# A change to a kernel

A Trainium2 kernel in raw Bass. Each change is traced through the code before it is run; then its result is given, and at the end why.

## The inputs

From the reference program:

~~~python
kernel_name = 'mk_flamingo_gated_d2_seqx_r4_d26c5f'
~~~

The reference program's inputs, by name, type and shape:

~~~text
x: float32 [1, 2048, 256]
ctx_1024: float32 [1, 1601, 256]
mask_BxS2_bk0: bool [1, 1601]
g_xattn: float32 [2]
g_ffn: float32 [2]
L0_xattn_g1: float32 [256]
L0_xattn_b1: float32 [256]
L0_xattn_g2: float32 [256]
L0_xattn_b2: float32 [256]
L0_xattn_Wq: float32 [256, 1024]
L0_xattn_Wkv: float32 [256, 2048]
L0_xattn_Wout: float32 [1024, 256]
L0_ffn_router_w: float32 [256, 8]
L0_ffn_router_b: float32 [8]
L0_ffn_W1: float32 [8, 256, 128]
L0_ffn_b1: float32 [8, 128]
L0_ffn_W2: float32 [8, 128, 256]
L0_ffn_b2: float32 [8, 256]
L1_xattn_Wq: float32 [256, 256]
L1_xattn_bq: float32 [256]
L1_xattn_Wk: float32 [256, 256]
L1_xattn_bk: float32 [256]
L1_xattn_Wv: float32 [256, 256]
L1_xattn_bv: float32 [256]
L1_xattn_Wo: float32 [256, 256]
L1_xattn_bo: float32 [256]
L1_ffn_w_gate: float32 [1024, 256]
L1_ffn_w_up: float32 [1024, 256]
L1_ffn_w_down: float32 [256, 1024]
~~~

## The kernel

This version passes the check below. Parts that the changes do not touch are left out, as marked.

~~~python
import concourse.bass as bass
from concourse import mybir
from contextlib import ExitStack
FP32 = mybir.dt.float32
FP16 = mybir.dt.float16
BF16 = mybir.dt.bfloat16
ALU = mybir.AluOpType
ACT = mybir.ActivationFunctionType
AX = mybir.AxisListType
P = 128
D = 256
DC = D // P
# ... lines 13 to 18 left out
QB = 512
NU = TOK // QB
HALF = P // 2
EPS = 1e-5
WSCALE = 16.0
# ... lines 24 to 50 left out
def allocate(nc, ctx):
    m = Memory()
    def sb(name, shape, dt=FP32):
        return ctx.enter_context(nc.sbuf_tensor(name, shape, dt))
# ... lines 55 to 60 left out
    m.tg = sb("tanh_gates", [P, 4])
    m.slot = [ctx.enter_context(nc.psum_tensor(f"slot{n}", [P, 1024], FP32)) for n in range(2)]
    m.bank = [ctx.enter_context(nc.psum_tensor(f"bank{n}", [P, 512], FP32)) for n in range(2)]
    m.wide = ctx.enter_context(nc.psum_tensor("wide", [P, 1024], FP32))
    return m
def stage_setup(nc, m, x_in, gates_in, rows, ctx_in):
    with Semaphores(nc, "setup") as sem, ExitStack() as ctx:
# ... lines 68 to 91 left out
        def _(act):
            act.wait_ge(gates_sem, 16)
            nc.scalar.activation(m.tg[:, :], gates[:, :], ACT.Tanh)
def stage_norm(nc, m, tag, src, nt, hi=None, lo=None, norms=1, affine=None, rows=None, ahead_of_use=(), context=None):
    groups = [list(range(a, min(a + 4, nt))) for a in range(0, nt, 4)] if rows is None else []
    with Semaphores(nc, tag) as sem, ExitStack() as ctx:
        def sb(name, shape, dt=FP32):
            return ctx.enter_context(nc.sbuf_tensor(f"{tag}_{name}", shape, dt))
# ... lines 100 to 139 left out
        def _(dve):
# ... lines 141 to 147 left out
            nc.vector.reciprocal(rstd[:, :], std[:, :]).then_inc(rstd_done, 1)
            dve.wait_ge(rstd_done, 1)
            dve.wait_ge(aggregated, nt)
            if norms == 2:
                nc.vector.tensor_tensor(var2[:, :], mv[:, :, 1], rstd[:, :], ALU.mult).then_inc(rstd_done, 1)
                dve.wait_ge(rstd_done, 2)
                nc.vector.tensor_tensor(var2[:, :], var2[:, :], rstd[:, :], ALU.mult).then_inc(var2_done, 1)
                dve.wait_ge(std_done, 2)
                nc.vector.reciprocal(var2[:, :], std[:, :]).then_inc(rstd_done, 1)
                dve.wait_ge(rstd_done, 3)
                nc.vector.tensor_tensor(rstd[:, :], rstd[:, :], var2[:, :], ALU.mult).then_inc(rstd_done, 1)
                dve.wait_ge(rstd_done, 4)
            for t in range(nt):
                nc.vector.tensor_scalar(xn[:, t, :], src[:, t, :], mv[:, t, 0:1], rstd[:, t:t + 1],
                                        ALU.subtract, ALU.mult).then_inc(normed, 1)
# ... lines 163 to 171 left out
        def _(act):
# ... lines 173 to 180 left out
            for g, tiles in enumerate(groups):
                w = len(tiles) * P
                for c in range(DC):
                    n = g * DC + c
                    act.wait_ge(turned, n + 1)
                    if affine is None:
                        nc.scalar.activation(hi[:, c, g * 512:g * 512 + w], m.slot[n % 2][:, 0:w], ACT.Copy).then_inc(hi_done, 1)
# ... lines 188 to 190 left out
                    nc.scalar.activation(y[:, n % 2, 0:w], m.slot[n % 2][:, 0:w], ACT.Identity,
                                         bias=gb[:, 1, c:c + 1], scale=gb[:, 0, c:c + 1]).then_inc(y_ready, 1)
                    act.wait_ge(y_ready, n + 1)
                    nc.scalar.activation(hi[:, c, g * 512:g * 512 + w], y[:, n % 2, 0:w], ACT.Copy).then_inc(hi_done, 1)
# ... lines 195 to 206 left out
class Latent:
    def __init__(self):
# ... lines 209 to 211 left out
        self.q_scale, self.gate = 0.125, 0
        self.ring = 6
        self.units = self.groups * NU
        self.steps = self.units * self.nt
        self.blocks = QB // P
        self.full = 7
        self.lead = self.nt + 4
        self.kchunks = [(a, 512) for a in range(0, NX * P, 512)] + [(NX * P + a, min(512, CTXP - a)) for a in range(0, CTXP, 512)]
        self.nx = NX * P // 512
        self.tail_at, self.tail = 1536, CTX - 1536
        self.vgroups = [list(range(a, min(a + 4, self.nt))) for a in range(0, self.nt, 4)]
# ... lines 223 to 231 stand in the diff
    NT, NL, R, S = a.nt, a.nl, a.ring, a.steps
    assert a.nkq == 12 and a.nv == 8 and len(a.turns) == a.kq_turns + a.v_turns
    with Semaphores(nc, "a0") as sem, ExitStack() as ctx:
        def sb(name, shape, dt=FP32):
            return ctx.enter_context(nc.sbuf_tensor(f"a0_{name}", shape, dt))
        w_st = sb("w_staged", [P, 3 * DC * P])
        w_hi, w_lo = sb("w_hi", [P, 3 * DC * P], FP16), sb("w_lo", [P, 3 * DC * P], FP16)
        w16, wscale = sb("w_scaled", [P, 3 * DC * P]), sb("w_scale", [P, 1])
        wo = [sb(f"wo{n}", [P, D]) for n in range(2)]
        kh = [sb(f"k_hi{n}", [P, a.keys], FP16) for n in range(2)]
        kl = [sb(f"k_lo{n}", [P, a.keys], FP16) for n in range(2)]
        qh = [sb(f"q_hi{n}", [P, TOK], FP16) for n in range(2)]
        ql = [sb(f"q_lo{n}", [P, TOK], FP16) for n in range(2)]
        val = [sb(f"val{n}", [P, NT, P]) for n in range(2)]
        prob = sb("prob", [P, R, 2 * QB])
        acc_v, acc_p = sb("acc_v", [P, 2, 2 * QB]), sb("acc_p", [P, 2, 2 * QB])
        shift = [sb(f"shift{n}", [P, a.blocks, P], FP16) for n in range(2)]
        ones16, ones = sb("ones16", [P, P], FP16), sb("ones", [P, HALF])
# ... lines 250 to 256 stand in the diff
        mbias = sb("mask_bias", [P, NT])
        pairs = m.wide[:, :].rearrange("p (h n) -> p h n", h=2)
        av, side = m.bank
        w_loaded, w_scaled, w_split, wo_loaded = sem("w_loaded"), sem("w_scaled"), sem("w_split"), sem("wo_loaded")
        wscale_set, mask_loaded, zeroed, prep = sem("wscale_set"), sem("mask_loaded"), sem("zeroed"), sem("prep")
        proj_done, hi_done, lo_done = sem("proj_done"), sem("hi_done"), sem("lo_done")
        masks_ready, zeroed_rows, replaced, v_done = sem("masks_ready"), sem("zeroed_rows"), sem("replaced"), sem("v_done")
        scores_ready, probs_ready, av_done = sem("scores_ready"), sem("probs_ready"), sem("av_done")
        max_ready, max_used = sem("max_ready"), sem("max_used")
# ... lines 266 to 272 stand in the diff
            return a.turns.index((u, t)) if (u, t) in a.turns else None
        def kq(g, c):
            return 12 * g + c + 1
        def vals(g, v):
            return 8 * g + v + 1
        order = [("proj", 0, i) for i in range(a.kq_turns + a.v_turns)]
        for w in range(a.units):
            for t in range(NT):
                order.append(("scores", w, t))
                i = proj_turn(w % NU, t)
                if i is not None and w // NU + 1 < a.groups:
                    order.append(("proj", w // NU + 1, i))
# ... lines 285 to 292 left out
        def half(what, z):
            return m.slot[slot_of[what]][:, z * QB:(z + 1) * QB]
        def key_chunk(c):
            return c if c < a.nx else c - NU if c >= a.nx + NU else None
        def chunk(g, c):
            n = key_chunk(c)
            if n is not None:
                at, w = a.kchunks[n]
                return kh[g % 2][:, at:at + w], kl[g % 2][:, at:at + w], w
            at = (c - a.nx) * QB
            return qh[g % 2][:, at:at + QB], ql[g % 2][:, at:at + QB], QB
        @block.sync
        def _(sp):
# ... lines 306 to 309 left out
            for g in range(1, a.groups):
                sp.wait_ge(w_split, g)
                sp.dma_start(w_st[:, :], w_in[g, :, :]).then_inc(w_loaded, 16)
                if g >= 2:
                    sp.wait_ge(out_ready, 2 * NU * (g - 1))
# ... lines 315 to 317 left out
        def _(pool):
            def split(g):
                scale = wscale[:, 0:1].broadcast_to([P, 3 * DC * P])
# ... lines 321 to 323 left out
                nc.gpsimd.tensor_tensor(w_hi[:, :], w_st[:, :], scale, ALU.mult)
                nc.gpsimd.tensor_tensor(w16[:, :], w_st[:, :], scale, ALU.mult).then_inc(w_scaled, 1)
                pool.wait_ge(w_scaled, g + 1)
                nc.gpsimd.tensor_tensor(w_lo[:, :], w16[:, :], w_hi[:, :], ALU.subtract).then_inc(w_split, 1)
            def add(w, t):
# ... lines 329 to 332 left out
                    pool.wait_ge(den_ready, w - 1)
                pool.wait_ge(probs_ready, k + 1)
                acc = acc_p[:, w % 2, :]
                before = acc
                if n == 0:
                    before = prob[:, (w * NT + a.pool_tiles[0]) % R, :]
                else:
                    pool.wait_ge(added_p, adds_p * w + n)
                nc.gpsimd.tensor_tensor(acc, before, prob[:, k % R, :], ALU.add).then_inc(added_p, 1)
            def add_up(w):
                pool.wait_ge(added_v, adds_v * (w + 1))
# ... lines 344 to 361 stand in the diff
            nc.gpsimd.memset(neg_max[:, :, :], 0.0)
            nc.gpsimd.memset(ones16[:, :], 1.0)
            nc.gpsimd.memset(ones[:, :], 1.0).then_inc(zeroed, 1)
            for w in range(a.units):
                g, u = divmod(w, NU)
                for t in range(NT):
                    if u == 0 and t == 4 and g + 1 < a.groups:
# ... lines 369 to 385 stand in the diff
                what = ("proj", g, i)
                for z in range(2):
                    act.wait_ge(proj_done, 20 * g + 2 * i + z + 1)
                    if i < a.kq_turns:
                        c = 2 * i + z
                        hi, _, w = chunk(g, c)
                        scale = (a.q_scale if key_chunk(c) is None else 1.0) / WSCALE
                        nc.scalar.activation(hi, half(what, z)[:, 0:w], ACT.Copy, scale=scale).then_inc(hi_done, 1)
                    else:
                        tiles = a.vgroups[2 * (i - a.kq_turns) + z]
                        dst = val[g % 2][:, tiles[0]:tiles[-1] + 1, :].rearrange("p t c -> p (t c)")
                        nc.scalar.activation(dst, half(what, z)[:, 0:len(tiles) * P], ACT.Copy, scale=1.0 / WSCALE).then_inc(v_done, 1)
            def take_raw(w):
                act.wait_ge(av_done, (w + 1) * NT)
# ... lines 400 to 410 stand in the diff
                if k >= R:
                    act.wait_ge(av_done, k - R + 1)
                    v, s = divmod(k - R, NT)
                    if s in a.pool_tiles:
                        act.wait_ge(added_p, adds_p * v + max(a.pool_tiles.index(s), 1))
                    else:
                        act.wait_ge(added_v, adds_v * v + max(a.dve_tiles.index(s), 1))
                slot = m.slot[slot_of["scores", w, t]]
                nc.scalar.activation(prob[:, k % R, :], slot[:, :], ACT.Exp, bias=mbias[:, t:t + 1]).then_inc(probs_ready, 1)
            for i in range(a.kq_turns + a.v_turns):
                project(0, i)
            act.wait_ge(prep, 1)
            for w in range(a.units):
                g, u = divmod(w, NU)
# ... lines 425 to 440 stand in the diff
                what = ("proj", g, i)
                for z in range(2):
                    c = 2 * i + z
                    hi, lo, w = chunk(g, c)
                    scale = (a.q_scale if key_chunk(c) is None else 1.0) / WSCALE
                    dve.wait_ge(hi_done, kq(g, c))
                    nc.vector.scalar_tensor_tensor(lo, half(what, z)[:, 0:w], scale, hi, ALU.mult, ALU.subtract).then_inc(lo_done, 1)
            def pair(n):
                w, i = divmod(n, NT)
                dve.wait_ge(max_ready, n + 1)
                if i == 0 and w >= 2:
# ... lines 452 to 465 left out
            def shift_of(w):
                dve.wait_ge(turned, w + 1)
                rows = side[:, 0:P].rearrange("p (o q) -> p o q", o=1).broadcast_to([P, a.blocks, P])
                mine = pick[:, :].rearrange("p (j o) -> p j o", o=1).broadcast_to([P, a.blocks, P])
                nc.vector.tensor_tensor(shift[w % 2][:, :, :], rows, mine, ALU.mult).then_inc(shift_ready, 1)
            def add(w, t):
                n, k = a.dve_tiles.index(t) - 1, w * NT + t
                if n < 0:
                    return
                if n == 0 and w >= 2:
                    dve.wait_ge(total_ready, w - 1)
                dve.wait_ge(probs_ready, k + 1)
                acc = acc_v[:, w % 2, :]
                before = acc
                if n == 0:
                    before = prob[:, (w * NT + a.dve_tiles[0]) % R, :]
                else:
                    dve.wait_ge(added_v, adds_v * w + n)
                nc.vector.tensor_tensor(acc, before, prob[:, k % R, :], ALU.add).then_inc(added_v, 1)
# ... lines 485 to 496 stand in the diff
            dve.wait_ge(masks_ready, 1)
            parts = [(x, ct, c) for x, ct in ((m.xh, m.ch), (m.xl, m.cl)) for c in range(DC)]
            for x, ct, c in parts:
                nc.vector.tensor_tensor(ct[:, c, :], ct[:, c, :], valid[:, :], ALU.mult).then_inc(zeroed_rows, 1)
            for n, (x, ct, c) in enumerate(parts):
                dve.wait_ge(zeroed_rows, n + 1)
                nc.vector.scalar_tensor_tensor(ct[:, c, :], hidden[:, :], x[:, c, 0:1], ct[:, c, :], ALU.mult, ALU.add).then_inc(replaced, 1)
            nc.vector.memset(mbias[:, 0:NL], 0.0)
            nc.vector.tensor_tensor(pick[:, :], m.ident[:, 0:a.blocks], m.ident[:, HALF:HALF + a.blocks], ALU.add)
            nc.vector.tensor_scalar(mbias[:, NL:NT], mcol_u8[:, :], -1.0, -MASKED, ALU.add, ALU.mult).then_inc(prep, 1)
            dve.wait_ge(prep, 1)
# ... lines 508 to 511 left out
                if n == NT - 1:
                    max_of(0)
            shift_of(0)
            for w in range(a.units):
                g, u = divmod(w, NU)
                for t in range(NT):
                    n = w * NT + t + a.lead
                    if n < S:
                        pair(n)
                    if t == a.last_pair and w + 1 < a.units:
                        max_of(w + 1)
                    if t == a.turn_at and w + 1 < a.units:
# ... lines 524 to 529 stand in the diff
                        add(w - 1, t + NT - 2)
                    i = proj_turn(u, t)
                    if i is not None and i < a.kq_turns and g + 1 < a.groups:
                        project(g + 1, i)
            for t in range(NT, NT + 2):
                if t - 2 in a.dve_tiles:
# ... lines 536 to 541 stand in the diff
                at = (what * DC + c) * P
                return part[:, at:at + P]
            def free_slot(what):
                n = order.index(what) if what[0] == "proj" else place[what]
                if n >= 2:
                    pe.wait_ge(*freed(n - 2))
            def project(g, i):
                what = ("proj", g, i)
                free_slot(what)
                pe.wait_ge(w_split, g + 1)
                for z in range(2):
                    out = half(what, z)
                    if i < a.kq_turns:
                        c = 2 * i + z
                        key = key_chunk(c) is not None
                        at, w = a.kchunks[key_chunk(c)] if key else ((c - a.nx) * QB, QB)
                        tokens = at < NL * P
# ... lines 559 to 561 left out
                        at -= 0 if tokens else NL * P
                        for q, (wt, lo) in enumerate([(w_hi, 0), (w_hi, 1), (w_lo, 0)]):
                            for d in range(DC):
                                ins = nc.tensor.matmul(out[:, 0:w], weights(wt, 1 if key else 0, d), src[lo][:, d, at:at + w],
                                                       start=(q == 0 and d == 0), stop=(q == 2 and d == DC - 1))
                    else:
                        for b, t in enumerate(a.vgroups[2 * (i - a.kq_turns) + z]):
                            src = (m.xh, m.xl) if t < NL else (m.ch, m.cl)
                            at = (t if t < NL else t - NL) * P
                            for q, (wt, lo) in enumerate([(w_hi, 0), (w_hi, 1), (w_lo, 0)]):
                                for d in range(DC):
                                    ins = nc.tensor.matmul(out[:, b * P:(b + 1) * P], src[lo][:, d, at:at + P], weights(wt, 2, d),
                                                           start=(q == 0 and d == 0), stop=(q == 2 and d == DC - 1))
                    ins.then_inc(proj_done, 1)
            def pair(n):
# ... lines 577 to 583 left out
                for j in blocks:
                    q0 = u * QB + j * P
# ... lines 586 to 594 left out
            def scores(w, t):
# ... lines 596 to 603 left out
                ks, qs = slice(t * P, (t + 1) * P), slice(u * QB, (u + 1) * QB)
# ... lines 605 to 613 left out
            def values(w, t):
                g, u = divmod(w, NU)
                k = w * NT + t
                if t == 0:
                    if u == 0:
                        pe.wait_ge(v_done, vals(g, a.nv - 1))
                    if w:
                        pe.wait_ge(raw_ready, w)
                pe.wait_ge(probs_ready, k + 1)
                for h in range(2):
                    r = slice(h * HALF, (h + 1) * HALF)
                    ins = nc.tensor.matmul(av[r, :], val[g % 2][:, t, r], prob[:, k % R, h * QB:(h + 1) * QB],
                                           start=(t == 0), stop=(t == NT - 1), tile_position=(0, h * HALF))
                ins.then_inc(av_done, 1)
            def sums(w):
                pe.wait_ge(total_ready, w + 1)
                for h in range(2):
                    ins = nc.tensor.matmul(side[h * HALF:(h + 1) * HALF, :], ones[:, :], acc_p[:, w % 2, h * QB:(h + 1) * QB],
                                           start=True, stop=True, tile_position=(0, h * HALF))
                ins.then_inc(den_ready, 1)
            def outputs(w, z):
                g = w // NU
                if z == 0:
# ... lines 637 to 643 stand in the diff
                ins.then_inc(out_ready, 1)
# ... lines 645 to 651 stand in the diff
                project(0, i)
            for n in range(a.lead):
                if n == NT:
                    turn(0)
                pair(n)
                if n % 6 == 5 and n // 6 < a.v_turns:
                    project(0, a.kq_turns + n // 6)
            pe.wait_ge(prep, 1)
            for w in range(a.units):
                g, u = divmod(w, NU)
                for t in range(NT):
# ... lines 663 to 677 left out
                    if w and t == a.sums_at:
                        sums(w - 1)
                    for z in range(2):
                        if w and t == a.out_at[z]:
                            outputs(w - 1, z)
                    if t == a.turn_at and w + 1 < a.units:
# ... lines 684 to 687 left out
            last = a.units - 1
# ... lines 689 to 693 left out
class Attention:
    def __init__(self, name, latents, head, heads, q_scale, biased, gate):
# ... lines 696 to 704 left out
        self.gate = gate
# ... lines 706 to 713 left out
        self.nblock = QB // self.qblock
# ... lines 715 to 721 left out
        self.dve_tiles = [t for t in range(self.nt) if t not in self.pool_tiles] if not self.stacked else []
        if self.stacked:
            self.raw_at, self.den_after, self.pieces, self.att_at, self.out_after = 3, 4, 4, 9, 12
        else:
            self.raw_at, self.den_after, self.pieces, self.att_at, self.out_after = 2, 4, 2, 8, 12
        self.turn_after, self.res_at = 2, self.out_after + 2
        assert NU == 4 and AHEAD == 2
def stage_attention(nc, m, a, w_in, wo_in, mask_in, bv_in=None, bo_in=None, ahead_of_use=()):
    NT, NL, KEYS = a.nt, a.nl, a.keys
    NK, NV = len(a.kchunks), len(a.vgroups)
# ... lines 732 to 738 left out
    with Semaphores(nc, a.name) as sem, ExitStack() as ctx:
        def sb(name, shape, dt=FP32):
            return ctx.enter_context(nc.sbuf_tensor(f"{a.name}_{name}", shape, dt))
# ... lines 742 to 746 left out
        def weights(half, what, c):
            at = (what * DC + c) * P
            return half[:, at:at + P]
# ... lines 750 to 761 left out
        prob = sb("prob", [P, RP, 2 * QB])
        if not a.stacked:
            acc_v, acc_p = sb("acc_v", [P, 2, 2 * QB]), sb("acc_p", [P, 2, 2 * QB])
# ... lines 765 to 767 left out
        rden = sb("rden", [P, QB])
        att = sb("att", [P, QB])
        gated = sb("gated", [P, 2 * QB])
# ... lines 771 to 792 left out
        raw_ready = sem("raw_ready")
        den_ready, inverted = sem("den_ready"), sem("inverted")
        att_ready, out_ready = sem("att_ready"), sem("out_ready")
        gated_ready, res_added = sem("gated_ready"), sem("res_added")
# ... lines 797 to 820 left out
        for u in range(NU):
            for t, z in sorted(room[u]):
                for _ in range(room[u][t, z]):
                    n = len(banks[u])
                    used = banks[u][-1] if n else 1
                    banks[u].append((used + 1) % (3 if t > a.den_after + a.pieces else 2) if used < 2 else 0)
# ... lines 827 to 829 left out
        def consumed(k, i):
# ... lines 831 to 833 left out
            return gated_ready, place(i, u)
# ... lines 835 to 841 left out
        def _(sp):
# ... lines 843 to 851 left out
            def lay_q(u, i):
                wait(sp, scores_ready, i * STEPS + (u + 1) * NS if i is not None else 0)
                c = slice(u * QB, (u + 1) * QB)
# ... lines 855 to 865 left out
            def lay_shift(i, u):
                sp.wait_ge(shift_ready, i * NU + u + 1)
                for h in range(G):
                    dst = q_op[h][-1][HALF:HALF + 1, u * QB:(u + 1) * QB].rearrange("o (j q) -> o j q", q=QW)
# ... lines 870 to 885 left out
            def group(i, last=False):
# ... lines 887 to 891 left out
                sp.wait_ge(out_ready, place(i, 0))
# ... lines 893 to 921 left out
        def _(pool):
            def split(n):
                scale = wscale[:, 0:1].broadcast_to([P, 3 * DC * P])
                pool.wait_ge(w_loaded, n * 16 + 16)
                nc.gpsimd.tensor_tensor(w_hi[:, :], w_st[:, 0:3 * DC * P], scale, ALU.mult)
                if a.biased:
                    nc.gpsimd.tensor_tensor(qk_bias[:, :], w_st[:, 3 * DC * P:], bscale[:, :], ALU.mult)
                nc.gpsimd.tensor_tensor(w16[:, :], w_st[:, 0:3 * DC * P], scale, ALU.mult).then_inc(split16, 1)
                pool.wait_ge(split16, n + 1)
                nc.gpsimd.tensor_tensor(w_lo[:, :], w16[:, :], w_hi[:, :], ALU.subtract).then_inc(w_split, 1)
            def divide(i, u):
                pool.wait_ge(raw_ready, place(i, u))
                pool.wait_ge(inverted, place(i, u))
                nc.gpsimd.tensor_tensor(att[:, :], att[:, :], rden[:, :], ALU.mult).then_inc(att_ready, 1)
            def residual(i, u):
                pool.wait_ge(gated_ready, place(i, u))
                pool.wait_ge(res_added, place(i, u))
                o = (u - 1) % NU
                xs = m.x[:, 4 * o:4 * o + 4, :].rearrange("p t d -> p (t d)")
                nc.gpsimd.tensor_tensor(xs, gated[:, :], xs, ALU.add).then_inc(res_added, 1)
            def add_up(i, u):
                pool.wait_ge(added_v, summed(a.dve_tiles, i, u, 0))
                pool.wait_ge(added_p, summed(a.pool_tiles, i, u, 0))
                acc = acc_p[:, (u - 1) % 2, :]
                nc.gpsimd.tensor_tensor(acc, acc, acc_v[:, (u - 1) % 2, :], ALU.add).then_inc(total_ready, 1)
            def add(i, u, t):
# ... lines 948 to 958 left out
                nc.gpsimd.tensor_tensor(acc_p[:, u % 2, :], before, prob[:, k % RP, :], ALU.add).then_inc(added_p, 1)
            def group(i, last=False):
                for u in range(NU):
                    for t in range(NS):
# ... lines 963 to 967 left out
                        if t == a.att_at:
                            divide(i, u)
                        if t == a.res_at:
                            residual(i, u)
                        if t in a.pool_tiles:
                            add(i, u, t)
# ... lines 974 to 991 left out
            if a.biased:
                for t in range(NX):
                    nc.gpsimd.tensor_tensor(m.x[:, t, :], m.x[:, t, :], bos[:, :], ALU.add)
            nc.gpsimd.memset(gated[:, 0:1], 0.0).then_inc(res_added, 1)
# ... lines 996 to 1000 left out
            divide(a.groups, 0)
            residual(a.groups, 0)
        @block.scalar
        def _(act):
            def project_values(it):
                g0, y0 = groups_before(it), y_before(it)
                for n, tiles in enumerate(a.vgroups):
# ... lines 1008 to 1010 left out
                    if a.biased:
                        act.wait_ge(y_used, y0 + n - RY + 1)
                        nc.scalar.activation(y[:, n % RY, 0:w], src, ACT.Copy, scale=1.0 / WSCALE).then_inc(proj_read, 1)
                    else:
                        dst = val[:, tiles[0]:tiles[-1] + 1, :].rearrange("p t c -> p (t c)")
                        nc.scalar.activation(dst, src, ACT.Copy, scale=1.0 / WSCALE).then_inc(proj_read, 1)
            def project_next(it, n0):
# ... lines 1018 to 1020 left out
                for j in range(NKQ):
                    n, b = n0 + j, (yn + j) % RY
                    c0, w = a.kchunks[j][:2] if j < NK else ((j - NK) * QB, QB)
# ... lines 1024 to 1029 left out
                    scale = (1.0 if j < NK else a.q_scale) / WSCALE
                    if a.biased:
                        bias = qk_bias[:, 1:2] if j < NK else qk_bias[:, 0:1]
                        nc.scalar.activation(y[:, b, 0:w], src, ACT.Identity, bias=bias, scale=scale)
                        nc.scalar.activation(hi, src, ACT.Identity, bias=bias, scale=scale).then_inc(proj_read, 1)
                    else:
                        nc.scalar.activation(y[:, b, 0:w], src, ACT.Copy, scale=scale)
                        nc.scalar.activation(hi, src, ACT.Copy, scale=scale).then_inc(proj_read, 1)
            def take_raw(i, u):
                act.wait_ge(av_done, (i * NU + u) * NT + 1)
                nc.scalar.activation(att[:, :], m.bank[(u - 1) % 2][:, :], ACT.Copy).then_inc(raw_ready, 1)
            def gate_outputs(i, u, slot):
                act.wait_ge(out_ready, place(i, u))
                nc.scalar.activation(gated[:, :], m.slot[slot][:, :], ACT.Copy, scale=m.tg[:, a.gate:a.gate + 1]).then_inc(gated_ready, 1)
            def group(i, last=False):
                project_values(i + 1)
                if not a.stacked:
                    act.wait_ge(added_p, summed(a.pool_tiles, i, 0, 0))
                    act.wait_ge(added_v, summed(a.dve_tiles, i, 0, 0))
                for u in range(NU):
                    if u == NEXT_AT and not last:
                        project_next(i + 1, NV)
                    for t in range(NS):
# ... lines 1053 to 1058 left out
                        if k >= RP:
                            o = (k - RP) // PAIRS
                            act.wait_ge(av_done, i * TILES + o + 2)
                            for tiles, added in ((a.pool_tiles, added_p), (a.dve_tiles, added_v)):
# ... lines 1063 to 1076 left out
        def _(dve):
# ... lines 1078 to 1095 left out
            link(nc.vector.tensor_scalar(mbias[:, NL:NT], mcol_u8[:, :], -1.0, -MASKED, ALU.add, ALU.mult))
            if a.biased:
# ... lines 1098 to 1100 left out
                link(nc.vector.tensor_scalar(bos[:, :], bo[:, :], m.tg[:, a.gate:a.gate + 1], None, ALU.mult))
            nc.vector.memset(rden[:, 0:1], 0.0).then_inc(prep, 1)
            nc.vector.memset(rden[:, 1:2], 0.0).then_inc(av_done, 1)
            nc.vector.memset(rden[:, 2:3], 0.0).then_inc(added_p, 1)
            nc.vector.memset(rden[:, 3:4], 0.0).then_inc(added_v, 1)
            def project_values(it, group):
                g0 = groups_before(it)
                for n, tiles in enumerate(a.vgroups if a.biased else []):
# ... lines 1109 to 1111 left out
                    nc.vector.tensor_tensor(val[:, tiles[0]:tiles[-1] + 1, :],
                                            y[:, n % RY, 0:w * P].rearrange("p (t c) -> p t c", c=P),
                                            row.broadcast_to([P, w, P]), ALU.add).then_inc(y_used, 1)
            def project_next(it, n0):
                g0, yn = groups_before(it), n0 if a.biased else 0
                for j in range(NKQ):
                    key = j < NK
                    c0, w = a.kchunks[j][:2] if key else ((j - NK) * QB, QB)
# ... lines 1120 to 1123 left out
                    if key and not a.kchunks[j][2]:
                        b0 = c0 - NL * P
                        km = kmask[:, b0:b0 + w]
                        nc.vector.scalar_tensor_tensor(km, hi[:, c0:c0 + w], k0, valid[:, b0:b0 + w],
                                                       ALU.subtract, ALU.mult).then_inc(kmask_part, 1)
                        dve.wait_ge(kmask_part, it * (NK - NL // 4) + (j - NL // 4) + 1)
                        nc.vector.tensor_scalar(km, km, k0, None, ALU.add)
# ... lines 1131 to 1151 left out
            def add(i, u, t):
                if t not in a.dve_tiles[1:]:
                    return
                n, k = a.dve_tiles.index(t) - 1, u * NT + t
# ... lines 1156 to 1158 left out
                if n == 0:
                    before = prob[:, (u * NT + a.dve_tiles[0]) % RP, :]
                else:
                    before = acc_v[:, u % 2, :]
                    dve.wait_ge(added_v, summed(a.dve_tiles, i, u, n))
                nc.vector.tensor_tensor(acc_v[:, u % 2, :], before, prob[:, k % RP, :], ALU.add).then_inc(added_v, 1)
            def invert(i, u, piece):
                if piece == 0:
                    dve.wait_ge(den_ready, place(i, u))
                c = slice(piece * QB // a.pieces, (piece + 1) * QB // a.pieces)
                ins = nc.vector.reciprocal(rden[:, c], m.bank[(u - 1) % 2][:, c])
                if piece == a.pieces - 1:
                    ins.then_inc(inverted, 1)
            def group(i, last=False):
                project_values(i + 1, i)
                for u in range(NU):
# ... lines 1175 to 1178 left out
                    for t in range(NS):
                        if 0 <= t - a.den_after - 1 < a.pieces:
# ... lines 1181 to 1186 left out
                        if not a.stacked:
                            if t:
                                add(i, u, t - 1)
                            elif u:
                                add(i, u - 1, NT - 1)
                    if finding:
                        max_of_unit(ahead(i, u))
                if not a.stacked:
                    add(i, NU - 1, NT - 1)
# ... lines 1196 to 1207 left out
            for piece in range(a.pieces):
                invert(a.groups, 0, piece)
        @block.tensor
        def _(pe):
# ... lines 1212 to 1224 left out
            def project_next(it, n0):
                g0 = groups_before(it)
                wait(pe, w_split, 1 if n0 == 0 else 0)
                for j in range(NKQ):
                    n, key = n0 + j, j < NK
                    c0, w, tokens = a.kchunks[j] if key else ((j - NK) * QB, QB, True)
# ... lines 1231 to 1248 left out
            def wide_free(unit, bank):
                if max_before[bank] is None and bank == 2:
                    pe.wait_ge(inverted, unit - AHEAD + 1)
# ... lines 1252 to 1267 left out
            def scores(i, u, s, k, groups, beside):
# ... lines 1269 to 1276 left out
                for z in range(2):
                    h = first_head + z
                    for n in range(n_pass):
                        ins = nc.tensor.matmul(m.slot[k % 2][:, z * QB:(z + 1) * QB], k_op[h][n][:, t * P:(t + 1) * P],
                                               q_op[h][n][:, u * QB:(u + 1) * QB], start=(n == 0), stop=(n == n_pass - 1))
# ... lines 1282 to 1284 left out
            def values(i, u, t, groups):
# ... lines 1286 to 1292 left out
                for h in range(G):
                    r = slice(h * PITCH, (h + 1) * PITCH)
                    ins = nc.tensor.matmul(m.bank[u % 2][r, :], val[:, t, r], prob[:, (k + h // 2) % RP, h % 2 * QB:(h % 2 + 1) * QB],
                                           start=(t == 0), stop=(t == NT - 1), tile_position=(0, h * PITCH))
                ins.then_inc(av_done, 1)
            def sums(i, u):
                pe.wait_ge(raw_ready, place(i, u))
                if a.stacked:
                    nc.tensor.matmul(m.bank[(u - 1) % 2][:, :], spread[:, :], att[:, :], start=True, stop=True).then_inc(den_ready, 1)
                    return
                pe.wait_ge(total_ready, place(i, u))
                for h in range(2):
                    ins = nc.tensor.matmul(m.bank[(u - 1) % 2][h * HALF:(h + 1) * HALF, :], ones[:, :],
                                           acc_p[:, (u - 1) % 2, h * QB:(h + 1) * QB], start=True, stop=True)
                ins.then_inc(den_ready, 1)
            def outputs(i, u, slot):
                if u == 1:
                    pe.wait_ge(wo_loaded, i * 16 + 16)
                pe.wait_ge(att_ready, place(i, u))
                for j in range(QB // P):
                    ins = nc.tensor.matmul(m.slot[slot][:, j * D:(j + 1) * D], att[:, j * P:(j + 1) * P], wo[:, :], start=True, stop=True)
                ins.then_inc(out_ready, 1)
# ... lines 1315 to 1365 left out
    def sb(name, shape):
        return ctx.enter_context(nc.sbuf_tensor(f"moe_{name}", shape, FP32))
# ... lines 1368 to 1373 left out
def stage_experts(nc, m, gate, weights):
    NB = TOK // QB
    STEPS = NB * NE
    with Semaphores(nc, "moe") as sem, ExitStack() as ctx:
        def sb(name, shape, dt=FP32):
            return ctx.enter_context(nc.sbuf_tensor(f"moe_{name}", shape, dt))
# ... lines 1380 to 1390 left out
        h = sb("hidden", [P, 2, QB])
        y, y_h, y_l = sb("y", [P, 2, QB]), sb("y_hi", [P, 2, QB], FP16), sb("y_lo", [P, 2, QB], FP16)
# ... lines 1393 to 1414 left out
        def _(act):
            for n, (w, hi, lo, s) in enumerate(splits):
                nc.scalar.activation(flat(w), flat(w), ACT.Copy, scale=s).then_inc(w_hi_done, 1)
                act.wait_ge(w_hi_done, 2 * n + 1)
                nc.scalar.activation(flat(hi), flat(w), ACT.Copy).then_inc(w_hi_done, 1)
            act.wait_ge(shifted, 1)
            nc.scalar.activation(flat(lg), flat(lg), ACT.Exp).then_inc(exp_done, 1)
            for g in range(NB):
                act.wait_ge(wt_turned, g + 1)
                nc.scalar.activation(wt_h[:, g * QB:(g + 1) * QB], sbank(g), ACT.Copy).then_inc(wt_read, 1)
            for n in range(STEPS):
# ... lines 1426 to 1429 left out
                nc.scalar.activation(h[:, n % 2, :], hbank(n), ACT.Gelu, bias=b1[:, e:e + 1], scale=1.0 / WSCALE).then_inc(h_done, 1)
# ... lines 1431 to 1433 left out
                nc.scalar.activation(y_h[:, n % 2, :], y[:, n % 2, :], ACT.Copy).then_inc(yh_done, 1)
        @block.vector
        def _(dve):
# ... lines 1437 to 1444 left out
            link(nc.vector.tensor_scalar(tgs[:, :], m.tg[:, gate:gate + 1], 1.0 / WSCALE, None, ALU.mult))
# ... lines 1446 to 1448 left out
            link(nc.vector.scalar_tensor_tensor(lg[:, :, :], logits, 1.0 / WSCALE, rbb, ALU.mult, ALU.add))
# ... lines 1450 to 1454 left out
            link(nc.vector.reciprocal(total[:, :], total[:, :]))
            link(nc.vector.tensor_tensor(lg[:, :, :], lg[:, :, :], col(total), ALU.mult))
# ... lines 1457 to 1459 left out
            link(nc.vector.tensor_tensor(pair_sum[:, :], top[:, :, 0], top[:, :, 1], ALU.add))
            link(nc.vector.reciprocal(pair_sum[:, :], pair_sum[:, :]))
# ... lines 1462 to 1466 left out
            link(nc.vector.tensor_tensor(left[:, :, :], left[:, :, :], lg[:, :, :], ALU.mult))
            nc.vector.tensor_tensor(wt[:, :, 0:NE], left[:, :, :], col(pair_sum), ALU.mult).then_inc(weights_done, 1)
            for g in range(NB):
                dve.wait_ge(wt_read, g + 1)
                nc.vector.tensor_tensor(wt_l[:, g * QB:(g + 1) * QB], sbank(g), wt_h[:, g * QB:(g + 1) * QB],
                                        ALU.subtract).then_inc(wt_ready, 1)
            def residual(b):
                dve.wait_ge(step_used, (b + 1) * NE)
                for z in range(2):
                    xs = m.x[:, 4 * b + 2 * z:4 * b + 2 * z + 2, :].rearrange("p t d -> p (t d)")
                    ins = nc.vector.scalar_tensor_tensor(xs, obank(b, z), tgs[:, 0:1], xs, ALU.mult, ALU.add)
                ins.then_inc(out_used, 1)
            for n in range(STEPS):
# ... lines 1480 to 1482 left out
                nc.vector.tensor_tensor(y[:, n % 2, :], sbank(n), h[:, n % 2, :], ALU.mult).then_inc(y_done, 1)
                dve.wait_ge(yh_done, n + 1)
                nc.vector.tensor_tensor(y_l[:, n % 2, :], y[:, n % 2, :], y_h[:, n % 2, :], ALU.subtract).then_inc(yl_done, 1)
                if b and e == 1:
                    residual(b - 1)
            residual(NB - 1)
        @block.tensor
        def _(pe):
# ... lines 1491 to 1499 left out
            def first(n):
# ... lines 1501 to 1507 left out
                for wv, half in ((w1_h, m.xh), (w1_h, m.xl), (w1_l, m.xh)):
                    for c in range(DC):
                        ins = nc.tensor.matmul(hbank(n), wv[:, c, e, :], half[:, c, b * QB:(b + 1) * QB], start=(q == 0), stop=(q == 5))
                        q += 1
                ins.then_inc(h_ready, 1)
            def spread(n):
# ... lines 1514 to 1516 left out
                for q, half in enumerate((wt_h, wt_l)):
                    ins = nc.tensor.matmul(sbank(n), pick[:, e, :], half[:, b * QB:(b + 1) * QB], start=(q == 0), stop=(q == 1))
                ins.then_inc(spread_ready, 1)
            def second(n):
                b, e = divmod(n, NE)
                if e == 0:
                    if b >= 2:
                        pe.wait_ge(out_used, b - 1)
                    for j in range(4):
                        for q, (half, bv) in enumerate(((wt_h, b2_h), (wt_h, b2_l), (wt_l, b2_h))):
                            nc.tensor.matmul(obank(b, j // 2)[:, (j % 2) * D:(j % 2 + 1) * D],
                                             half[:, b * QB + j * P:b * QB + (j + 1) * P], bv[:, :],
# ... lines 1529 to 1553 left out
def stage_quantised(nc, m, xn, gate, wf, out):
    KF = FF // P
    with Semaphores(nc, "ffn") as sem, ExitStack() as ctx:
        def sb(name, shape, dt=FP32):
            return ctx.enter_context(nc.sbuf_tensor(f"ffn_{name}", shape, dt))
# ... lines 1559 to 1584 left out
        def _(dve):
# ... lines 1586 to 1591 left out
            for n in range(3):
                ins = nc.vector.tensor_reduce(wsum[:, n:n + 1], wf[n][:, :], AX.X, ALU.add, apply_absolute_value=True)
# ... lines 1594 to 1598 left out
            link(nc.vector.reciprocal(ascale[:, :], amax[:, :]))
            nc.vector.tensor_scalar(ascale[:, :], ascale[:, :], 127.0, None, ALU.mult)
            link(nc.vector.tensor_scalar(adq[:, :], amax[:, :], 1.0 / 127.0, None, ALU.mult))
            dve.wait_ge(wmean_done, 1)
            link(nc.vector.tensor_scalar(wmean[:, :], m.bank[0][:, 0:3], 1.0 / (FF * D), 1e-5, ALU.mult, ALU.max))
            link(nc.vector.reciprocal(wscale[:, :], wmean[:, :]))
            nc.vector.tensor_scalar(gs[:, :], adq[:, :], wmean[:, 0:1], None, ALU.mult)
            nc.vector.tensor_scalar(gain[:, :], wmean[:, 2:3], m.tg[:, gate:gate + 1], None, ALU.mult)
            nc.vector.tensor_scalar(us[:, :], adq[:, :], wmean[:, 1:2], None, ALU.mult).then_inc(scales_ready, 1)
            for n in range(3):
                link(nc.vector.tensor_scalar(wf[n][:, :], wf[n][:, :], wscale[:, n:n + 1], ROUND, ALU.mult, ALU.add))
# ... lines 1610 to 1614 left out
            def residual(t):
                dve.wait_ge(down_ready, t + 1)
                nc.vector.scalar_tensor_tensor(m.x[:, t, :], m.bank[1][:, 0:D], hdq[:, t % 2:t % 2 + 1], m.x[:, t, :], ALU.mult, ALU.add).then_inc(x_done, 1)
            take_x(0)
            take_x(1)
            for t in range(NX):
                dve.wait_ge(up_ready, t + 1)
                dve.wait_ge(silu_done, t + 1)
                nc.vector.scalar_tensor_tensor(hh[:, t % 2, :], m.slot[1][:, :], us[:, t:t + 1], sg[:, t % 2, :],
                                               ALU.mult, ALU.mult).then_inc(h_done, 1)
# ... lines 1625 to 1627 left out
                link(nc.vector.tensor_scalar(mx, mx, 1e-5, 1.0 / 127.0, ALU.max, ALU.mult))
                link(nc.vector.reciprocal(hscale[:, t % 2:t % 2 + 1], mx))
                link(nc.vector.tensor_scalar(hh[:, t % 2, :], hh[:, t % 2, :], hscale[:, t % 2:t % 2 + 1], ROUND, ALU.mult, ALU.add))
                nc.vector.tensor_scalar(hh[:, t % 2, :], hh[:, t % 2, :], ROUND, 127.0, ALU.subtract, ALU.min).then_inc(hi_ready, 1)
                link(nc.vector.tensor_scalar(hdq[:, t % 2:t % 2 + 1], mx, gain[:, :], None, ALU.mult))
                if t:
                    residual(t - 1)
                if t + 2 < NX:
                    take_x(t + 2)
            residual(NX - 1)
        @block.gpsimd
        def _(pool):
            pool.wait_ge(scales_ready, 1)
            for t in range(NX):
                if t >= 2:
                    pool.wait_ge(xt_turned, t - 1)
                nc.gpsimd.tensor_scalar(xi[:, t % 2, :], xn[:, t, :], ascale[:, t:t + 1], ROUND, ALU.mult, ALU.add).then_inc(xi_part, 1)
                pool.wait_ge(xi_part, t + 1)
                nc.gpsimd.tensor_scalar(xi[:, t % 2, :], xi[:, t % 2, :], ROUND, 127.0, ALU.subtract, ALU.min).then_inc(xi_ready, 1)
        def take_h(t, act):
# ... lines 1648 to 1650 left out
            nc.scalar.activation(ht[:, t % 2, :, :].rearrange("p k q -> p (k q)"), m.wide[:, :], ACT.Copy).then_inc(ht_ready, 1)
        @block.scalar
        def _(act):
            act.wait_ge(scales_ready, 1)
            for t in range(NX):
# ... lines 1656 to 1658 left out
                nc.scalar.activation(sg[:, t % 2, :], m.slot[0][:, :], ACT.Silu, scale=gs[:, t:t + 1]).then_inc(silu_done, 1)
# ... lines 1660 to 1802 left out
~~~

## The check

Each version is built for the chip and then run in the instruction-level simulator with its race detector on. The run must end, and the outputs must be finite and agree with the reference within bounds. A version can fail by a data race, a semaphore race, a deadlock, NaN or inf, wrong values, a read of memory that it has not written, or a refusal by the build. The simulator fills memory that was never written with NaN and refuses most reads of bytes that still belong to an earlier tile.

## Change 1, to the kernel above

~~~diff
--- before.py
+++ after.py
@@ -223,9 +223,9 @@
         self.nk, self.nkq, self.nv = len(self.kchunks), len(self.kchunks) + NU, len(self.vgroups)
         self.kq_turns, self.v_turns = self.nkq // 2, self.nv // 2
         self.turns = [(0, 11), (0, 21), (1, 11), (1, 21), (2, 5), (2, 11), (2, 21), (3, 5), (3, 11), (3, 21)]
-        self.sums_at, self.invert_at, self.pieces, self.divide_at, self.out_at = 9, 10, 4, 14, (17, 19)
+        self.sums_at, self.invert_at, self.pieces, self.divide_at, self.out_at = 9, 12, 4, 16, (17, 19)
         self.last_pair, self.turn_at = 24, 25
-        self.dve_tiles = [2, 7, 12, 17, 22, 27]
+        self.dve_tiles = [5, 7, 9, 15, 17]
         self.pool_tiles = [t for t in range(self.nt) if t not in self.dve_tiles]
 def stage_latent(nc, m, w_in, wo_in, mask_in):
     a = Latent()
@@ -250,7 +250,7 @@
         pick = sb("pick", [P, a.blocks])
         part_max = sb("part_max", [P, 2, 2, a.blocks, a.full + 1])
         neg_max = sb("neg_max", [P, 2, HALF])
-        rden, att, gated = sb("rden", [P, QB]), sb("att", [P, QB]), sb("gated", [P, 2, QB])
+        att = sb("att", [P, QB])
         valid_u8 = sb("valid_u8", [P, CTXP], mybir.dt.uint8)
         valid, hidden = sb("valid", [P, CTXP], FP16), sb("hidden", [P, CTXP], FP16)
         mcol_u8 = sb("mcol_u8", [P, NCT], mybir.dt.uint8)
@@ -266,7 +266,7 @@
         neg_ready, turned, shift_ready = sem("neg_ready"), sem("turned"), sem("shift_ready")
         added_v, added_p, total_ready = sem("added_v"), sem("added_p"), sem("total_ready")
         raw_ready, den_ready, inverted = sem("raw_ready"), sem("den_ready"), sem("inverted")
-        att_ready, out_ready, gated_ready, res_added = sem("att_ready"), sem("out_ready"), sem("gated_ready"), sem("res_added")
+        att_ready, out_ready, res_added = sem("att_ready"), sem("out_ready"), sem("res_added")
         block = ctx.enter_context(nc.Block())
         adds_v, adds_p = len(a.dve_tiles) - 1, len(a.pool_tiles) - 1
         def proj_turn(u, t):
@@ -344,18 +344,6 @@
                 pool.wait_ge(added_p, adds_p * (w + 1))
                 acc = acc_p[:, w % 2, :]
                 nc.gpsimd.tensor_tensor(acc, acc, acc_v[:, w % 2, :], ALU.add).then_inc(total_ready, 1)
-            def divide(w):
-                pool.wait_ge(raw_ready, w + 1)
-                pool.wait_ge(inverted, w + 1)
-                nc.gpsimd.tensor_tensor(att[:, :], att[:, :], rden[:, :], ALU.mult).then_inc(att_ready, 1)
-            def residual(w, z):
-                n = 2 * w + z
-                pool.wait_ge(gated_ready, n + 1)
-                if n:
-                    pool.wait_ge(res_added, n)
-                at = 4 * (w % NU) + 2 * z
-                xs = m.x[:, at:at + 2, :].rearrange("p t d -> p (t d)")
-                nc.gpsimd.tensor_tensor(xs, gated[:, z, :], xs, ALU.add).then_inc(res_added, 1)
             nc.gpsimd.memset(wscale[:, :], WSCALE).then_inc(wscale_set, 1)
             pool.wait_ge(wscale_set, 1)
             split(0)
@@ -369,17 +357,9 @@
                         split(g + 1)
                     if w and t == 2:
                         add_up(w - 1)
-                    if w and t == a.divide_at:
-                        divide(w - 1)
-                    for z in range(2):
-                        if w and t == a.out_at[z] + 2:
-                            residual(w - 1, z)
                     if t in a.pool_tiles:
                         add(w, t)
             add_up(a.units - 1)
-            divide(a.units - 1)
-            residual(a.units - 1, 0)
-            residual(a.units - 1, 1)
         @block.scalar
         def _(act):
             def project(g, i):
@@ -400,11 +380,6 @@
                 if w:
                     act.wait_ge(out_ready, 2 * w)
                 nc.scalar.activation(att[:, :], av[:, :], ACT.Copy).then_inc(raw_ready, 1)
-            def gate_half(w, z):
-                act.wait_ge(out_ready, 2 * w + z + 1)
-                if w:
-                    act.wait_ge(res_added, 2 * w + z - 1)
-                nc.scalar.activation(gated[:, z, :], side[:, :], ACT.Copy, scale=m.tg[:, a.gate:a.gate + 1]).then_inc(gated_ready, 1)
             def weigh(w, t):
                 k = w * NT + t
                 act.wait_ge(scores_ready, k + 1)
@@ -425,16 +400,11 @@
                 for t in range(NT):
                     if w and t == 2:
                         take_raw(w - 1)
-                    for z in range(2):
-                        if w and t == a.out_at[z] + 1:
-                            gate_half(w - 1, z)
                     weigh(w, t)
                     i = proj_turn(u, t)
                     if i is not None and g + 1 < a.groups:
                         project(g + 1, i)
             take_raw(a.units - 1)
-            gate_half(a.units - 1, 0)
-            gate_half(a.units - 1, 1)
         @block.vector
         def _(dve):
             def project(g, i):
@@ -485,12 +455,19 @@
             def invert(w, piece):
                 if piece == 0:
                     dve.wait_ge(den_ready, w + 1)
-                    if w:
-                        dve.wait_ge(att_ready, w)
                 c = slice(piece * QB // a.pieces, (piece + 1) * QB // a.pieces)
-                ins = nc.vector.reciprocal(rden[:, c], side[:, c])
-                if piece == a.pieces - 1:
-                    ins.then_inc(inverted, 1)
+                nc.vector.reciprocal(side[:, c], side[:, c]).then_inc(inverted, 1)
+            def divide(w):
+                dve.wait_ge(raw_ready, w + 1)
+                dve.wait_ge(inverted, a.pieces * (w + 1))
+                nc.vector.tensor_tensor(att[:, :], att[:, :], side[:, :], ALU.mult).then_inc(att_ready, 1)
+            def residual(w, z):
+                dve.wait_ge(out_ready, 2 * w + z + 1)
+                if w >= NU:
+                    dve.wait_ge(res_added, 2 * (w - NU) + z + 1)
+                at = 4 * (w % NU) + 2 * z
+                xs = m.x[:, at:at + 2, :].rearrange("p t d -> p (t d)")
+                nc.vector.scalar_tensor_tensor(xs, side[:, :], m.tg[:, a.gate:a.gate + 1], xs, ALU.mult, ALU.add).then_inc(res_added, 1)
             dve.wait_ge(mask_loaded, 32)
             nc.vector.tensor_copy(valid[:, :], valid_u8[:, :])
             nc.vector.tensor_scalar(hidden[:, :], valid_u8[:, :], -1.0, 1.0, ALU.mult, ALU.add).then_inc(masks_ready, 1)
@@ -524,6 +501,11 @@
                         shift_of(w + 1)
                     if w and 0 <= t - a.invert_at < a.pieces:
                         invert(w - 1, t - a.invert_at)
+                    if w and t == a.divide_at:
+                        divide(w - 1)
+                    for z in range(2):
+                        if w and t == a.out_at[z] + 1:
+                            residual(w - 1, z)
                     if t - 2 in a.dve_tiles:
                         add(w, t - 2)
                     elif w and t + NT - 2 in a.dve_tiles:
@@ -536,6 +518,9 @@
                     add(a.units - 1, t - 2)
             for piece in range(a.pieces):
                 invert(a.units - 1, piece)
+            divide(a.units - 1)
+            residual(a.units - 1, 0)
+            residual(a.units - 1, 1)
         @block.tensor
         def _(pe):
             def weights(part, what, c):
@@ -637,7 +622,7 @@
                     pe.wait_ge(att_ready, w + 1)
                     pe.wait_ge(wo_loaded, 16 * (g + 1))
                 else:
-                    pe.wait_ge(gated_ready, 2 * w + 1)
+                    pe.wait_ge(res_added, 2 * w + 1)
                 for b in range(2):
                     j = 2 * z + b
                     ins = nc.tensor.matmul(side[:, b * D:(b + 1) * D], att[:, j * P:(j + 1) * P], wo[g % 2][:, :], start=True, stop=True)
@@ -645,7 +630,7 @@
             def turn(w):
                 pe.wait_ge(neg_ready, w + 1)
                 if w >= 2:
-                    pe.wait_ge(gated_ready, 2 * (w - 1))
+                    pe.wait_ge(res_added, 2 * (w - 1))
                 nc.tensor.transpose(side[:, 0:P], neg_max[:, :, :].rearrange("p h c -> p (h c)"), m.ident[:, :]).then_inc(turned, 1)
             place = {what: n for n, what in enumerate(order)}
             for i in range(a.kq_turns):
~~~

### Trace

1. The hunks in order.
- `Latent`: `invert_at` 10→12, `divide_at` 14→16; `dve_tiles` goes from six tiles ending at 27 to `[5, 7, 9, 15, 17]`; `pool_tiles` is the complement.
- Buffers: `rden` and `gated` go, `att` stays. Semaphore `gated_ready` goes.
- Pool loses `divide` and `residual`. ACT loses `gate_half`.
- DVE: `invert` works in place on `side` (one bank) and increments `inverted` per piece. `divide` and `residual` are new there, called at t = 16 and at t = 18, 20, and again in the tail.
- PE: `outputs` with z = 1, and `turn`, now wait on `res_added`.

2. Operand legality. `reciprocal(side, side)` is fp32 PSUM in and out on VectorE. `divide` reads `att` from SBUF and `side` from PSUM. `residual` reads `side`, the [P, 1] pointer `m.tg` and `xs`. Each has at most one PSUM tensor input, which is what the Trainium skill's PSUM page allows, pointer scalars not counted. Shapes: `xs` is 2·256 = 512 columns and `side` is 512. SBUF use shrinks.

3. Sizes. `a.nv == 8` with groups of four gives NT from 29 to 32. `assert NU == 4 and AHEAD == 2` gives NU = 4. `adds_v` becomes 4 and `adds_p` becomes NT − 6.

4. Does the ring of 6 still hold the first pair of DVE tiles? Tile 5 is read by the add of tile 7, and its slot is rewritten by tile 11. `weigh` for tile 11 waits `added_v` ≥ 4v + max(0, 1), which is that add. Tile 15 is index 3; tile 21 waits 4v + 3, reached by adds 7, 9 and 15. Tile 17 is index 4; tile 23 waits 4v + 4. Pool still begins with tiles 0 and 1. The counts agree.

5. Do the `inverted` counts fit? Four pieces give 4 per unit, and `dve.wait_ge(inverted, a.pieces * (w + 1))` waits 4, 8, and so on. This closes the write-then-read of `side` on DVE, where the skill says queue order alone is not enough. `raw_ready` covers the ACT write of `att`.

6. Is `att` rewritten too early? `take_raw(w)` waits `out_ready` ≥ 2w, so both output halves of unit w−1 have read it. The dropped `att_ready` wait guarded only `rden`, which no longer exists.

7. Can the new DVE order deadlock? In unit w, DVE at t = 12 needs `den_ready` from PE's `sums` at t = 9, which needs Pool's `add_up` at t = 2. That needs the previous unit's adds, of which DVE issued its own last at t = 19 of unit w−1. At t = 18 the residual needs `outputs(w-1, 0)` at PE t = 17, which needs `att_ready` from DVE t = 16. PE at t = 19 needs DVE t = 18; DVE at t = 20 needs PE t = 19. DVE's add of tile 17 at t = 19 releases only tile 23. No cycle appears in the printed lines; the ordering of PE's scores and values in the loop is left out.

8. Guards on `side` inside a unit. `outputs(w, 0)` waits `att_ready` ≥ w+1, after `divide` read `side`. `outputs(w, 1)` waits `res_added` ≥ 2w+1, after `residual(w, 0)`. `residual` increments once each, so unit w ends at 2w+2.

9. Who orders `residual(w-1, 1)` before the next PE write after `outputs(w-1, 1)`? Normally that is `turn(w + 1)` at t = 25, with `res_added` ≥ 2w. For w = 1, `turn(2)` waits 2, which is `residual(0, 1)`. A middle unit closes the same way.

10. The last unit, L = `a.units - 1`. The condition `if t == a.turn_at and w + 1 < a.units` is false, so no `turn` runs. The next write of `side` is `sums(L)`, whose only wait is `pe.wait_ge(total_ready, w + 1)`. Does `total_ready` reach back to `residual(L-1, 1)`? It comes from Pool's `add_up(L)`, which waits `added_v` ≥ 4(L+1) and `added_p`.
Before the change Pool itself ran `residual(L-1, 1)` at t = 21, waiting `gated_ready`, ahead of `add_up(L)`. That chain carried the order. It was removed with the block.

11. Does `added_v` carry it instead? DVE's last add in unit L is tile 17, called as `add(w, t - 2)` at t = 19. `residual(L-1, 1)` is called at t = 20, after it. The former list ended at tile 27, whose add falls at t = 29, beyond t = 20; the new list has no add that late. So the increment Pool waits on precedes the read of `side`.

12. Other DVE signals after t = 20 in unit L: `pair(n)` fails `n < S`; `max_of` and `shift_of` need `w + 1 < a.units`; `project` needs `g + 1 < a.groups`. None runs. ACT's `weigh` waits `av_done`, `added_p`, `added_v` and scores, none downstream of that residual. `take_raw(L)` waits `out_ready`, a PE signal. The only increment is `res_added` = 2L, and the printed PE waits in unit L ask for 2(L−1)+1 = 2L−1 in `outputs(L-1, 1)`. `outputs(L, 1)` asks for more, but comes after `sums(L)`.

13. Consequence: PE's `sums(L)` writes all 128 partitions of bank `side` while nothing printed orders it after DVE's read in `residual(L-1, 1)`. That is an unordered read and write, and a bank conflict under the PSUM page's rule for two engines on one bank × quadrant. PE's tail, lines 689–693, is left out; a wait there could close it.

14. Remaining places. `m.x` is now touched only by DVE here, and the `w >= NU` wait on `res_added` covers the earlier write of the same tiles. `acc_v` reuse still waits `total_ready`. After `sums(L)`, the DVE tail waits `den_ready`, `raw_ready`, `inverted` and `out_ready` in turn.

15. Weighing: values, counts and operands hold, and no hang shows. The one fault is the lost chain at the last unit, through the removed Pool residual and the shortened DVE tile list. It does not depend on data, so a detector that checks ordering should report it even though some ten tiles usually separate the two accesses. The forecast is a data race on `side`, with the unseen tail as the main doubt.

Verdict before the run: it fails with a data race (chance of passing: 24 in 100).

### Result

The version failed with a data race.

~~~text
PsumBankConflict: PSUM bank conflict (core 0): PE WRITE(bank1) and the earlier DVE READ(bank1) both use PSUM bank 5, partitions 0-31, and nothing orders them: the earlier instruction is DVE instruction #1557 and engine PE is only synchronized with DVE instructions through #1556.
Prior Instruction I-10086 : DVE TensorScalarPtr wait:S[a0_res_added]>=54 out=[dt.float32@x_res_set+2560:[[4096, 128], [1, 512]]] in=[dt.float32@bank1_set:[[512, 128], [1, 512]], dt.float32@tanh_gates_set:[[4, 128], [1, 1]], dt.float32@x_res_set+2560:[[4096, 128], [1, 512]]] op0=AluOpType.mult reverse0=False op1=AluOpType.add reverse1=False apply_transpose=False is_tensor_scalar_addr=False is_scalar_tensor_tensor=True is_tensor_tensor_scan=False negate_second_output=False  update:S[a0_res_added]++1
Current Instruction I-26837 :  PE Matmult wait:S[a0_total_ready]>=32 out=[dt.float32@bank1_set:[[512, 64], [1, 512]]] in=[dt.float32@a0_acc_p_set+1024:[[2048, 128], [1, 512]], dt.float32@a0_ones_set:[[64, 128], [1, 64]]] start_tensor_calc=True stop_tensor_calc=True tile_size=(128, 64) tile_position=(0, 0) 
~~~

## Trying a fix

Step 13 found this fault. DVE #1557 is `residual(30, 1)`: its wait of 54 is 2·(30 − 4) + 1 + 1. The PE write is `sums(31)`, since `total_ready` ≥ 32 is w + 1. Bank 5 holds `side`; the order needed is `res_added` ≥ 2·31 = 62.

~~~diff
--- before.py
+++ after.py
@@ -612,4 +612,6 @@
                 ins.then_inc(av_done, 1)
             def sums(w):
+                if w:
+                    pe.wait_ge(res_added, 2 * w)
                 pe.wait_ge(total_ready, w + 1)
                 for h in range(2):
~~~

`res_added` reaches 2w exactly when `residual(w - 1, 1)` completes, so `sums(w)` cannot overwrite `side` before that read. For earlier units `turn(w + 1)` already waits for the same count. The residual at t = 20 of unit w needs only earlier PE outputs, so no cycle arises, and the next increment needs `sums(w)` itself. No space is added. A second hidden fault in the last unit's tail or in a later stage is the remaining risk. Chance of passing: 89 in 100.

The patched version passed the check.

The pass confirms that the added wait orders `sums(31)` after `residual(30, 1)` and brings no deadlock or wrong values in the check; the patched version was not run on a chip. The patch cures the fault. In earlier units from w = 1, `turn(w + 1)` already waits for the same count, so nothing is held back there. In the last unit only the unsafe overlap goes, and the change stays whole. The residual at t = 20 does not need only PE outputs, as the try put it: from unit NU on it also waits for an earlier `res_added`, which DVE itself raised before, so that wait brings no cycle either.

## Why change 1 failed

The deciding rule, from the Trainium skill's PSUM page and the message, is that accesses by two engines to one bank × quadrant must be ordered. Before the change, ACT's `gate_half` read `side`, and `gated_ready` carried that read to Pool's `residual`, which ran ahead of `add_up` in Pool's program order. On a chip an overlap would raise `PSUM_COLLISION` and corrupt the read. The gap of several tiles makes it unlikely, and it was not run.

The trace in hindsight. Steps 10 to 12 decided it: the last unit has no `turn`, Pool's removed residual carried the order, and tile 17's add precedes the read.

One false phrase is in step 7: "releases only tile 23". That add is also the fourth `added_v` increment of its unit, which `add_up` needs for 4(w+1), as step 11 uses. The deadlock conclusion does not rest on it.

Steps 7 and 13 rested partly on left-out PE lines. The message settles the doubt about the tail: no wait there orders the pair. The pass of the patched version, with one added wait, supports the no-deadlock and value findings of steps 4 to 8 in the simulator. The trace named no second fault, and the run of the patched version showed none.

To carry over. When a block moves from one engine to another, list the semaphore chains its program order carried, and recheck each reuse of the PSUM banks and buffers it touches, above all in the last iteration, where guarded calls such as `turn` drop out. Check too whether a shortened work list ends a chain before the read it used to cover.
